# A change to a kernel

A Trainium2 kernel in raw Bass. Each change is traced through the code before it is run; then its result is given, and at the end why.

## The inputs

The reference program's inputs, by name, type and shape:

~~~text
x: float32 [6250, 64]
src: int32 [206250]
dst: int32 [206250]
edge_attr_16: float32 [206250, 16]
edge_attr_32: float32 [206250, 32]
L0_gnn_W1: float32 [80, 64]
L0_gnn_b1: float32 [64]
L0_gnn_Wres: float32 [64, 64]
L0_gnn_bres: float32 [64]
L1_gnn_Wq0: float32 [64, 64]
L1_gnn_bq0: float32 [64]
L1_gnn_Wk0: float32 [64, 64]
L1_gnn_bk0: float32 [64]
L1_gnn_Wv0: float32 [64, 64]
L1_gnn_bv0: float32 [64]
L1_gnn_We0: float32 [32, 64]
L1_gnn_Ws0: float32 [64, 64]
L1_gnn_bs0: float32 [64]
L1_gnn_Wq1: float32 [64, 64]
L1_gnn_bq1: float32 [64]
L1_gnn_Wk1: float32 [64, 64]
L1_gnn_bk1: float32 [64]
L1_gnn_Wv1: float32 [64, 64]
L1_gnn_bv1: float32 [64]
L1_gnn_We1: float32 [32, 64]
L1_gnn_Ws1: float32 [64, 64]
L1_gnn_bs1: float32 [64]
L1_gnn_Wq2: float32 [64, 64]
L1_gnn_bq2: float32 [64]
L1_gnn_Wk2: float32 [64, 64]
L1_gnn_bk2: float32 [64]
L1_gnn_Wv2: float32 [64, 64]
L1_gnn_bv2: float32 [64]
L1_gnn_We2: float32 [32, 64]
L1_gnn_Ws2: float32 [64, 64]
L1_gnn_bs2: float32 [64]
L1_gnn_prelu_a: float32 []
~~~

## The kernel

This version passes the check below. Parts that the changes do not touch are left out, as marked.

~~~python
import numpy as np
from contextlib import ExitStack
import concourse.bass as bass
from concourse import mybir
F32 = mybir.dt.float32
I32 = mybir.dt.int32
I16 = mybir.dt.int16
BF16 = mybir.dt.bfloat16
ALU = mybir.AluOpType
ACT = mybir.ActivationFunctionType
AX = mybir.AxisListType
BIG = 2.0 ** 99
EPS = 1e-5
T = 8
BE = 128 * T
BIAS = 6
W = 42
# ... lines 18 to 51 left out
def build(nc, z, a, ctx):
    B, NCOL, NT, SM = z.blocks, z.nc, z.tiles, z.smax
# ... lines 54 to 56 left out
    PIECE = [QUADS // 3, QUADS // 3, QUADS - 2 * (QUADS // 3)]
# ... lines 58 to 101 left out
    fl, flf = scratch(1, 2, B, I32), scratch(1, 2, B)
    wi, wf = scratch(1, 2, B, I32), scratch(1, 4, B)
    pe_, n3 = scratch(1, 4, B + 1), scratch(1, 2, SM)
# ... lines 105 to 108 left out
    dwide = Gall[:, 0:B * T].bitcast(I32)
    dnarrow = Gall[:, B * T:B * T + B * T // 2].bitcast(I16)
    srcT = sb("srcT", [128, 4 * KG])
    kb = sb("kb", [128, 128], I16)
    oh = [sb(f"oh{u}", [128, PIECE[2], 128]) for u in range(3)]
# ... lines 114 to 122 left out
    O = [sb(f"O{u}", [128, T, W]) for u in range(3)]
    Ob = [sb(f"Ob{u}", [128, T, W], BF16) for u in range(3)]
# ... lines 125 to 127 left out
    vj = [sb(f"vj{u}", [128, T, 64]) for u in range(3)]
    vals = [sb(f"vals{u}", [128, T, 66]) for u in range(3)]
    al = [sb(f"al{u}", [128, 2 * T]) for u in range(3)]
    tb = [sb(f"tb{u}", [16, 128]) for u in range(3)]
# ... lines 132 to 134 left out
    cont = [sb(f"cont{u}", [128, 1]) for u in range(3)]
# ... lines 136 to 140 left out
    X = sb("X", [W, 2, T + 1])
    Mm = sb("Mm", [W, 2])
    Mb = sb("Mb", [W, 8], BF16)
    d1 = sb("d1", [128, T, 2])
    df = sb("df", [W, 2])
    fb = [sb(f"fb{u}", [W, 66]) for u in range(3)]
    dd = sb("dd", [128, T, 2])
    pEall = pb("pE", [128, 3 * 512])
    pE = [pEall[:, 512 * u:512 * u + 512] for u in range(3)]
# ... lines 150 to 172 left out
    D16 = dram("D16", [B, BE], I16)
# ... lines 174 to 191 left out
    HB = B // 2
# ... lines 193 to 200 left out
    def sync_setup(e):
# ... lines 202 to 219 left out
        e.dma_start(pra[:, :], a["prelu"].rearrange("(a m) -> a m", a=1).to_broadcast([128, 1])).then_inc(s_w, 16)
    def scalar_setup(e):
# ... lines 222 to 224 left out
        e.activation(hT[64:128, :], ident[64:128, 64:65].to_broadcast([64, NCOL]), ACT.Copy).then_inc(su_A, 1)
        e.activation(acc[:, :], ones[0:66, 0:1].to_broadcast([66, NCOL]), ACT.Copy, scale=0.0).then_inc(su_A, 1)
# ... lines 227 to 241 left out
    def vector_setup(e):
# ... lines 243 to 254 left out
        e.tensor_scalar(wi[:, 1, :], wf[:, 0, :], 1.0 / W, None, ALU.mult).then_inc(su_V, 1)
# ... lines 256 to 258 left out
        e.scalar_tensor_tensor(wf[:, 0, :], wf[:, 1, :], -float(W), wf[:, 0, :], ALU.mult, ALU.add).then_inc(su_V, 1)
# ... lines 260 to 267 left out
        e.tensor_tensor(pe_[:, 0, 0:B], wf[:, 1, :], wf[:, 3, :], ALU.add).then_inc(su_V, 1)
        e.wait_ge(su_V, pSV["windows"])
        e.tensor_tensor(pe_[:, 0, 0:B], pe_[:, 0, 0:B], wf[:, 2, :], ALU.subtract).then_inc(su_V, 1)
        e.wait_ge(su_V, pSV["fix"])
        e.tensor_scalar(pe_[:, 0, 0:B], pe_[:, 0, 0:B], 1.0, None, ALU.add).then_inc(su_V, 1)
        e.wait_ge(su_V, pSV["windows1"])
        e.tensor_tensor_scan(pe_[:, 1, 1:B + 1], pe_[:, 3, 0:B], pe_[:, 0, 0:B], 0.0,
                             ALU.mult, ALU.add).then_inc(su_V, 1)
        e.wait_ge(su_V, pSV["scan"])
        e.scalar_tensor_tensor(pe_[:, 2, 0:B], pe_[:, 1, 0:B], -float(W), flf[:, 0, :],
                               ALU.mult, ALU.add).then_inc(su_V, 1)
        e.wait_ge(su_V, pSV["delta"])
        e.tensor_tensor(pe_[:, 0, 0:B - 1], pe_[:, 2, 1:B], pe_[:, 2, 0:B - 1], ALU.subtract).then_inc(su_V, 1)
        e.wait_ge(su_V, pSV["step"])
        e.memset(pe_[:, 0, B - 1:B], 0.0).then_inc(su_V, 1)
# ... lines 283 to 286 left out
        for k in range(2):
            e.tensor_scalar(cmp_[0:HB, k, :], iof[0:HB, :], pcol[0:HB, 0, k:k + 1], None,
                            ALU.is_ge).then_inc(su_V, 1)
            e.tensor_scalar(dlh[0:HB, k, :], ones[0:HB, :], pcol[0:HB, 1, k:k + 1], None,
                            ALU.mult).then_inc(su_V, 1)
        e.wait_ge(su_P, pSP["g1"])
        e.wait_ge(su_V, pSV["f0"])
        e.scalar_tensor_tensor(bf[:, :], iof[:, :], float(W), pG[:, 0:SM], ALU.mult, ALU.add).then_inc(su_V, 1)
        e.wait_ge(su_V, pSV["base"])
        e.tensor_scalar(bf[:, :], bf[:, :], f0[:, 0:1], idle, ALU.add, ALU.min).then_inc(su_V, 1)
        e.tensor_scalar(cmp_[:, 0, :], pS[:, 0:SM], float(B), idle, ALU.is_ge, ALU.mult).then_inc(su_V, 1)
# ... lines 298 to 301 left out
        e.tensor_scalar(tbl[:, :, 0], pS[:, 0:SM], float(B - 1), None, ALU.min).then_inc(su_V, 1)
        e.tensor_scalar(n3[:, 0, :], iof[0:1, :], 3.0, 4.0 + z.peel, ALU.mult, ALU.add).then_inc(su_V, 1)
        e.wait_ge(su_V, pSV["n0"])
        e.tensor_scalar(n3[:, 0, :], n3[:, 0, :], pe_[:, 1, B:B + 1], None, ALU.is_le).then_inc(su_V, 1)
        e.wait_ge(su_V, pSV["n1"])
        e.tensor_reduce(n3[:, 1, 0:1], n3[:, 0, :], AX.X, ALU.add).then_inc(su_V, 1)
# ... lines 308 to 319 left out
        e.tensor_scalar(pmf[:, 1:2], pmf[:, 0:1], float(W), -float(W), ALU.is_ge, ALU.mult).then_inc(su_V, 1)
        e.tensor_scalar(pmf[:, 2:3], pmf[:, 0:1], 2.0 * W, -float(W), ALU.is_ge, ALU.mult).then_inc(su_V, 1)
# ... lines 322 to 325 left out
        e.tensor_scalar(cmp_[:, 1, 0:W + 1], iof[:, 0:W + 1], 3.0, None, ALU.mult).then_inc(su_V, 1)
# ... lines 327 to 329 left out
        e.tensor_reduce(pmf[:, 4:5], cmp_[:, 1, 0:W + 1], AX.X, ALU.add).then_inc(su_V, 1)
# ... lines 331 to 335 left out
        for k, q in enumerate(order_q):
# ... lines 337 to 339 left out
            e.tensor_scalar(pQd[:, k:k + m], iof[:, q:q + m], 128.0, None, ALU.mult).then_inc(su_V, 1)
# ... lines 341 to 346 left out
        for u in range(3):
            e.memset(flg[u][:, :], 0.0).then_inc(su_V, 1)
            e.memset(vals[u][:, :, 64:66], 1.0).then_inc(su_V, 1)
    def tensor_setup(e):
        e.wait_ge(su_V, pSV["step0"])
        e.wait_ge(su_G, pSG["iota"])
        for k in range(2):
            e.matmul(pQ[0:HB, k:k + 1], pe_[:, 1, 1 + k:B + 1:2], ones[0:1, 0:1],
                     start=True, stop=True).then_inc(su_P, 1)
            e.matmul(pQ[0:HB, 2 + k:3 + k], pe_[:, 0, k:B:2], ones[0:1, 0:1],
# ... lines 357 to 366 left out
    key_hi = vj[0][0:KG, :, :].rearrange("p j c -> p (j c)").bitcast(I32)
    key_lo = vj[1][0:KG, :, :].rearrange("p j c -> p (j c)").bitcast(I32)
    key_n = vj[2][0:KG, 0:4, :].rearrange("p j c -> p (j c)").bitcast(I16)
# ... lines 370 to 392 left out
    def node_phase(name, kind, w, H, kv, qt):
# ... lines 394 to 396 left out
        tables = kind != "last"
# ... lines 398 to 419 left out
        col_bank = (pE[2], pY)
        kv_bank = (pE[0], pE[1])
        q_bank = (pQ, pE[0] if kv is None else pE[2])
# ... lines 423 to 453 left out
        pV, pP, pA, pG_ = place(oV), place(oP), place(oA), place(oG)
# ... lines 455 to 486 left out
        def columns_P(e, c):
# ... lines 488 to 491 left out
            if c >= 2:
                e.wait_ge(own["A"], pA["col", c - 2])
# ... lines 494 to 501 left out
        def rows_P(e, c):
            e.wait_ge(own["A"], pA["col", c])
            if c >= 2:
                e.wait_ge(own["A"], pA["ev", c - 2])
# ... lines 506 to 509 left out
        def query_P(e, c):
            e.wait_ge(own["A"], pA["col", c])
            if c >= 2:
                e.wait_ge(own["A"], pA["sk", c - 2])
# ... lines 514 to 542 left out
                             col_bank[c % 2][0:64, 0:128 * tiles_of[c]], func).then_inc(own["A"], 1)
# ... lines 544 to 555 left out
        def query_A(e, c):
# ... lines 557 to 565 left out
            e.wait_ge(own["A"], pA["qf", c])
            e.activation(stq[:, g, 0:m, 0:64], stg[:, g, 0:m, :], ACT.Copy).then_inc(own["A"], 1)
        def sync(e, between=None):
            if kv is not None:
                for c in range(NG):
                    e.wait_ge(own["A"], pA["ev", c])
# ... lines 572 to 599 left out
        def fold_V_ops(e, c):
# ... lines 601 to 610 left out
            e.tensor_tensor(
                val.rearrange("p t (h c) -> p t h c", h=H), pr[:, :, 0:64].rearrange("p t (h c) -> p t h c", h=H),
                den.unsqueeze(3).to_broadcast([128, m, H, 64 // H]), ALU.mult).then_inc(own["V"], 1)
            e.wait_ge(own["V"], pV["avg", c])
            e.tensor_tensor(val, val, skip, ALU.add).then_inc(own["V"], 1)
            e.wait_ge(own["V"], pV["val", c])
            if kind == "mean":
                e.scalar_tensor_tensor(xr, val, 0.0, xr, ALU.max, ALU.add).then_inc(own["V"], 1)
            elif kind == "last":
                e.tensor_tensor(xr, xr, val, ALU.add).then_inc(own["V"], 1)
            else:
                e.tensor_scalar(skip, val, 0.0, pra[:, 0:1], ALU.min, ALU.mult).then_inc(own["V"], 1)
                e.wait_ge(own["V"], pV["neg", c])
                e.scalar_tensor_tensor(val, val, 0.0, skip, ALU.max, ALU.add).then_inc(own["V"], 1)
        def norm_V_ops(e, n, fo):
            ts = slice(4 * fo[0], min(4 * fo[-1] + 4, NT))
            wide = [st[:, k, ts].unsqueeze(2).to_broadcast([128, ts.stop - ts.start, 64]) for k in range(4)]
            if folds:
                e.wait_ge(own["V"], pV[end_V, fo[-1]])
            e.tensor_reduce(st[:, 0, ts], XR[:, ts, :], AX.X, ALU.add).then_inc(own["V"], 1)
            e.wait_ge(own["V"], pV["sum", n])
            e.tensor_scalar(st[:, 0, ts], st[:, 0, ts], 1.0 / 64, None, ALU.mult).then_inc(own["V"], 1)
            e.wait_ge(own["V"], pV["mean", n])
            e.tensor_tensor(WK[:, ts, :], XR[:, ts, :], wide[0], ALU.subtract).then_inc(own["V"], 1)
            e.wait_ge(own["V"], pV["cen", n])
            e.tensor_tensor(SQ[:, ts, :], WK[:, ts, :], WK[:, ts, :], ALU.mult).then_inc(own["V"], 1)
            e.wait_ge(own["V"], pV["sq", n])
            e.tensor_reduce(st[:, 1, ts], SQ[:, ts, :], AX.X, ALU.add).then_inc(own["V"], 1)
            e.wait_ge(own["V"], pV["ssq", n])
            e.tensor_scalar(st[:, 1, ts], st[:, 1, ts], 1.0 / 64, EPS, ALU.mult, ALU.add).then_inc(own["V"], 1)
            e.wait_ge(own["A"], pA["std", n])
            e.reciprocal(st[:, 3, ts], st[:, 2, ts]).then_inc(own["V"], 1)
            e.wait_ge(own["V"], pV["rstd", n])
            e.tensor_tensor(WK[:, ts, :], WK[:, ts, :], wide[3], ALU.mult).then_inc(own["V"], 1)
        def query_V(e, c):
            g, m4 = c % SL, tiles_of[c]
            hi, lo, mi = (stq[:, g, 0:m4, 64 * k:64 * k + 64] for k in range(3))
            rr = rq[:, c % 2, 0:m4, :]
            e.wait_ge(own["A"], pA["hi", c])
            e.tensor_tensor(rr, stg[:, g, 0:m4, :], hi, ALU.subtract).then_inc(own["V"], 1)
            e.wait_ge(own["V"], pV["rr", c])
            e.tensor_copy(mi, rr).then_inc(own["V"], 1)
            e.wait_ge(own["V"], pV["mi", c])
            e.tensor_tensor(lo, rr, mi, ALU.subtract).then_inc(own["V"], 1)
        done = {k: (own[k], len(o)) for k, o in zip("VPAG", (oV, oP, oA, oG))}
        part_end = [pV[end_V, c1 - 1] if folds else 0 for c0, c1 in parts]
        return dict(V=vector, P=tensor, A=scalar, G=pool, S=sync, done=done,
                    kv_tables=list(zip(s_kv, kv_stored)), q_tables=list(zip(s_qt, qt_stored)),
                    parts=[(own["V"], v) for v in part_end])
    spare = sem("spare")
    def edge_pass(name, kind, l, heads, qtab, kvtab, eat):
        H, C = heads, 64 // heads
        scale = 1.0 / float(np.sqrt(np.float32(C)))
        att = kind == "att"
        AR = 64 + H
# ... lines 666 to 675 stand in the diff
                "V": ["C acc", "Z src", "Z O", "Z OT"],
                "P": ["A e", "B agg7", "A q"],
                "A": ["A relu"],
            }
        FULL = "ZABCD" if att else "ZABC"
        DRAIN = ("ABCD", "BCD", "CD", "D") if att else ("ABC", "BC", "C")
        lead = {"Z": 2, "A": 1, "B": 0, "C": -1, "D": -2}
        prog = {k: sem(f"{name}_{k}") for k in "VPA"}
        s_i = [sem(f"{name}_i{u}") for u in range(3)]
        s_e = [sem(f"{name}_e{u}") for u in range(3)]
        s_l = [sem(f"{name}_l{u}") for u in range(3)]
        s_g = [sem(f"{name}_g{u}") for u in range(3)] if att else None
        s_d = None if att else [sem(f"{name}_d{u}") for u in range(3)]
        s_f = sem(f"{name}_first_db") if att else None
        stage = {k: {o[2:]: o[0] for o in order[k]} for k in order}
        pos = {k: {o[2:]: n for n, o in enumerate(order[k])} for k in order}
        K = {k: len(order[k]) for k in order}
        NL = 6 if att else 1
        first_pick = 2 + z.peel
        pick_slot = first_pick % 3
        s_k = sem(f"{name}_k") if att else None
        sel_V = sem(f"{name}_sel") if att else None
        sums = [pSumY, pSumY, pSumY] if att else [pG, pQ, pY]
        columns = pIo if att else ioW[:, :]
        def val(k, o, s):
            t4 = s + (BIAS - lead[stage[k][o]])
            return t4.times(3 * K[k], 0) + (t4.c % 3) * K[k] + pos[k][o] + 1
        def after(e, k, o, s):
            e.wait_ge(prog[k], val(k, o, s))
        def opening(s):
            return isinstance(s.i, int) and s.c <= 1
        def hold(e):
            e.sem_inc(spare, 1)
# ... lines 709 to 726 left out
        def v_O(e, s):
# ... lines 728 to 730 left out
            return e.scalar_tensor_tensor(
                O[u][:, :, :], sdn[u][:, T:2 * T].unsqueeze(2).to_broadcast([128, T, W]),
                bf[:, bass.ds(s.value(), 1)],
                columns.unsqueeze(1).to_broadcast([128, T, W]), ALU.subtract, ALU.is_equal)
# ... lines 735 to 748 left out
        def v_cont(e, s):
            u, before = s.slot, (s - 1).slot
            if isinstance(s.i, int) and s.i == 0 and s.c == 0:
                return e.memset(cont[u][:, :], 0.0)
            return e.tensor_scalar(cont[u][:, :], sdn[before][:, 2 * T - 1:2 * T],
                                   bf[:, bass.ds(s.value(), 1)], None, ALU.is_equal)
        def sel_at(s, k):
            return s.times(5, k + 1 - 5 * (first_pick // 3))
        def v_sel(e, s, inc, n):
            u = s.slot
            to = G[u][:, LAST, :]
            e.tensor_scalar(quarter[:, :], sdn[u][:, LAST:T], 7, 3, ALU.logical_shift_right,
                            ALU.bitwise_and).then_inc(sel_V, 1)
            e.wait_ge(sel_V, sel_at(s, 0))
            e.tensor_tensor(msk[:, :], ioq[:, :], quarter[:, :].to_broadcast([128, 4]),
                            ALU.is_equal).then_inc(sel_V, 1)
            e.wait_ge(sel_V, sel_at(s, 1))
            after(e, "P", "gp", s - 1)
            e.tensor_scalar(to, pPick[:, 0, :], msk[:, 0:1], None, ALU.mult).then_inc(sel_V, 1)
            for k in range(1, 4):
                e.wait_ge(sel_V, sel_at(s, k + 1))
                i = e.scalar_tensor_tensor(to, pPick[:, k, :], msk[:, k:k + 1], to, ALU.mult, ALU.add)
                if k < 3:
                    i.then_inc(sel_V, 1)
            i.then_inc(inc, n)
        def v_oh(e, s):
            k = (s.slot - pick_slot) % 3
            m, f = PIECE[k], FROM[k]
            if k == 0:
                e.wait_ge(s_k, s.times(16, 16 * (2 - first_pick // 3)))
            return e.scalar_tensor_tensor(
                oh[s.slot][:, 0:m, :], kb[:, :].unsqueeze(1).to_broadcast([128, m, 128]), prow[:, 0:1],
                pQd[:, f:f + m].unsqueeze(2).to_broadcast([128, m, 128]), ALU.subtract, ALU.is_equal)
        def v_kj(e, s):
            u = s.slot
# ... lines 784 to 795 stand in the diff
            after(e, "P", "q", s)
            return e.tensor_tensor(kj[:, :, :], kj[:, :, :], pQ[:, :].rearrange("p (j c) -> p j c", c=64), ALU.mult)
        def v_alpha(e, s):
            u = s.slot
            after(e, "V", "prod", s)
            return e.tensor_reduce(al[u][:, 0:H * T].rearrange("p (h j) -> p j h", h=H),
                                   kj[:, :, :].rearrange("p j (h c) -> p j h c", h=H), AX.X, ALU.add)
        def v_flag(e, s):
            u = s.slot
            after(e, "A", "tb", s)
            return e.tensor_tensor(flg[u][0:H * T, 1:128], tb[u][0:H * T, 0:127], tb[u][0:H * T, 1:128],
                                   ALU.subtract)
        def v_scan(e, s):
            u = s.slot
            if opening(s):
                after(e, "V", "flag", s)
            after(e, "P", "aT", s)
            return e.tensor_tensor_scan(Fs[0:H * T, :], flg[u][0:H * T, :], pAT[0:H * T, :], -BIG, ALU.add, ALU.max)
        def masked(e, s, out):
            return e.tensor_tensor(out, pFb[:, 0:H * T].rearrange("p (h j) -> p j h", h=H),
                                   lm[s.slot][:, :].unsqueeze(2).to_broadcast([128, T, H]), ALU.mult)
        def v_fhi(e, s):
            after(e, "P", "Fb", s)
            return masked(e, s, fw[s.slot][:, :, 0:H])
        def v_fm(e, s):
            return masked(e, s, fm[:, :, 0:H])
        def v_flo(e, s):
            u = s.slot
            after(e, "V", "fm", s)
            return e.tensor_tensor(fw[u][:, :, H:2 * H], fm[:, :, 0:H], fw[u][:, :, 0:H], ALU.subtract)
        pmn = pMn[:, 0:(T + 1) * 3 * H].rearrange("p (j h) -> p j h", h=3 * H)
        pme = pMe[:, 0:T * 3 * H].rearrange("p (j h) -> p j h", h=3 * H)
        def v_cr(e, s):
            u = s.slot
            return e.tensor_scalar(cr[:, 0:3 * H], pme[:, T - 1, :], cont[u][:, 0:1], None, ALU.mult)
        def v_X(e, s):
            after(e, "P", "Mn", s)
            return e.tensor_reduce(X[:, 0:H, :], pmn.rearrange("p j (k h) -> p h j k", h=H), AX.X, ALU.add)
        def v_Mhi(e, s):
            after(e, "V", "X", s)
            return e.tensor_reduce(Mb[:, 0:H], X[:, 0:H, :], AX.X, ALU.max)
        def v_Mm(e, s):
            return e.tensor_reduce(Mm[:, 0:H], X[:, 0:H, :], AX.X, ALU.max)
        def v_Mlo(e, s):
            after(e, "V", "Mm", s)
            return e.tensor_tensor(Mb[:, H:2 * H], Mm[:, 0:H], Mb[:, 0:H], ALU.subtract)
        def v_df(e, s):
            return e.tensor_tensor(df[:, 0:H], X[:, 0:H, T], Mm[:, 0:H], ALU.subtract)
        def v_d1(e, s):
            u = s.slot
            return e.tensor_tensor(d1[:, :, 0:H], al[u][:, 0:H * T].rearrange("p (h j) -> p j h", h=H),
                                   pme[:, :, 0:H], ALU.subtract)
# ... lines 848 to 862 stand in the diff
                                  skip_runtime_bounds_check_because=clipped)
        def block_of(e, s):
            return nc.values_load(tbl[0:1, bass.ds(s.value(), 1), 0], [e.engine], min_val=0, max_val=B - 1,
                                  skip_runtime_bounds_check_because=clipped)
        def place_of(e, s):
            _, (b, base) = nc.values_load_multi_w_load_instructions(
                tbl[0:1, bass.ds(s.value(), 1), :], [e.engine], min_val=0, max_val=z.idle,
                skip_runtime_bounds_check_because=clipped)
            return nc.s_assert_within(b, 0, B - 1, skip_runtime_bounds_check_because=clipped), base
        base_of = {}
        def v_facc(e, s, fac=pFac, preset=False):
            if not preset:
                base_of[s.c] = base_at(e, s)
                after(e, "P", "aT", s + 3)
            c = acc[0:AR, bass.ds(base_of[s.c], 1)]
            return e.tensor_scalar(c, c, fac[0:AR, :], None, ALU.mult)
        def v_sum(e, s, out):
            c = acc[0:AR, bass.ds(base_of[s.c], W)]
            return e.tensor_tensor(c, c, out[0:AR, 0:W], ALU.add)
        def v_acc(e, s):
            if att:
                after(e, "V", "facc", s)
            else:
                base_of[s.c] = base_at(e, s)
                after(e, "V", "acc", s - 1)
                after(e, "P", "agg7", s)
            c = acc[0:AR, bass.ds(base_of[s.c], W)]
            return e.tensor_tensor(c, c, sums[s.slot][0:AR, 0:W], ALU.add)
        def p_e0(e, s):
            u = s.slot
            ge16(e, s_e, 1, s)
            if att:
                if isinstance(s.i, int) and s.c == 1:
                    after(e, "V", "vj", s - 1)
                    hold(e)
                return edges(e, u, 0)
            return e.matmul(pE[u][:, :], ea[u][:, 0:128], bd16[:, :], start=True, stop=False)
# ... lines 900 to 908 left out
        def p_OT(e, s, m):
            u = s.slot
            if m == 0:
                after(e, "A", "Ob", s)
                hold(e)
            return e.transpose(pOT[:, 128 * m:128 * m + 128], Ob[u][:, m, :, :].rearrange("p a b -> p (a b)"), idb[:, :])
        def p_q(e, s, j):
# ... lines 916 to 927 left out
            out = pQ if att else pE[u]
# ... lines 929 to 942 left out
        def p_Mn(e, s, j):
            u = s.slot
            if j == 0:
                after(e, "A", "Ob", s)
# ... lines 947 to 949 left out
            lhs = cmb[:, :] if j == T else Ob[u][:, j, :]
            rhs = cr[:, 0:3 * H] if j == T else fw[u][:, j, 0:3 * H]
            return e.matmul(pmn[:, j, :], lhs, rhs, start=False, stop=j == T)
        def p_Me(e, s, j):
            u = s.slot
            if j == 0:
                after(e, "V", "Mlo", s)
# ... lines 957 to 959 left out
        def p_agg(e, s, j, out=None):
# ... lines 961 to 964 left out
            return e.matmul(out[0:AR, 0:W], vals[u][:, j, 0:AR], O[u][:, j, :], start=j == 0, stop=j == T - 1)
        def p_gp(e, s):
            k = (s.slot - pick_slot) % 3
            after(e, "V", "oh", s)
            hold(e)
            if k == 0 and picks(s):
                after(e, "V", "sel", s)
                hold(e)
            for n in range(PIECE[k]):
                q = order_q[FROM[k] + n]
                m = min(4, NT - 4 * q)
                p = e.matmul(pG[:, 0:128 * m], oh[s.slot][:, n, :],
                             KVS[:, 4 * q:4 * q + m, :].rearrange("p t c -> p (t c)"),
                             start=k == 0 and n == 0, stop=k == 2 and n == PIECE[k] - 1)
            return p
        def p_fac(e, s, fac=pFac):
            return e.matmul(fac[0:AR, :], fb[s.slot][:, 0:AR], e0[0:W, :], start=True, stop=True)
        def a_tb(e, s):
            u = s.slot
            rows_for(e, s)
            return e.activation(tb[u][0:H * T, :], dr[u][0:H * T, :], ACT.Identity, scale=BIG)
        def a_lb(e, s):
            u = s.slot
            after(e, "V", "O", s)
            return e.activation(fw[u][:, :, 2 * H:3 * H], lm[u][:, :].unsqueeze(2).to_broadcast([128, T, H]),
                                ACT.Copy, scale=BIG)
        def a_Ob(e, s):
            u = s.slot
            return e.activation(Ob[u][:, :, :], O[u][:, :, :], ACT.Copy)
        def a_fb(e, s):
            after(e, "V", "df", s)
            return e.activation(
                fb[s.slot][:, 0:64].rearrange("p (h c) -> p h c", h=H),
                df[:, 0:H].unsqueeze(2).to_broadcast([W, H, C]), ACT.Exp, scale=scale)
        def a_fbw(e, s):
            return e.activation(fb[s.slot][:, 64:64 + H], df[:, 0:H], ACT.Exp, scale=scale)
# ... lines 1001 to 1008 stand in the diff
            return e.activation(vals[u][:, :, 0:64], pE[u][:, :].rearrange("p (j c) -> p j c", c=64), ACT.Relu)
        dV, dP, dA = (sem(f"{name}_drain_{k}") for k in "VPA") if att else (None, None, None)
        TAIL = z.tail
        HT = -(-TAIL // 4)
        TT = 4 * HT
        nV = place(["sel0", "kj0", "vj0", "flag0", "fhi1", "fm1", "flo1", "cr1", "prod0", "alpha0", "d1_2", "d_2",
                    "X1", "Mhi1", "Mm1", "Mlo1", "df1", "scan0", "vals2", "O0", "cr0", "d1_1", "d_1",
                    "fhi0", "fm0", "flo0", "vals1", "X0", "Mhi0", "Mm0", "Mlo0", "df0", "facc3", "acc3",
                    "d1_0", "d_0", "vals0", "facc2", "acc2", "facc1", "acc1", "facc0", "acc0"])
        nP = place(["Fb1", "q0", "Mn1", "aT0", "agg3", "Me1", "Fb0", "Mn0", "agg2", "Me0", "agg1", "fac0", "agg0"])
        nA = place(["tb0", "lb0", "w2", "fb1", "fbw1", "Ob0", "w1", "fb0", "fbw0", "w0"])
        bank = {3: pG, 2: pE[2], 1: pE[0], 0: pE[1]}
        fac_at = {k: bank[k][0:66, 64:65] for k in (3, 2, 1)}
        def vector_drain(e, n):
            s0 = At(n, 2 + z.peel)
            s1, s2, s3 = s0 - 1, s0 - 2, s0 - 3
            for s in (s3, s2, s1, s0):
                base_of[s.c] = base_at(e, s)
            after(e, "V", "scan", s1)
            full = first_pick // 3
            e.wait_ge(s_g[s0.slot], s0.times(16 * (T - 1), 16 * (min(TAIL, T - 1) + full)))
            if TAIL == T:
                v_sel(e, s0, dV, 1)
                e.wait_ge(dV, nV["sel0"])
            else:
                e.sem_inc(dV, 1)
# ... lines 1035 to 1040 stand in the diff
            e.wait_ge(dA, nA["tb0"])
            flags(e, s0).then_inc(dV, 1)
            e.wait_ge(dP, nP["Fb1"])
            masked(e, s1, fw[s1.slot][:, :, 0:H]).then_inc(dV, 1)
            masked(e, s1, fm[:, :, 0:H]).then_inc(dV, 1)
            e.wait_ge(dV, nV["fm1"])
            split_flo(e, s1).then_inc(dV, 1)
            v_cr(e, s1).then_inc(dV, 1)
            e.wait_ge(dV, nV["kj0"])
            e.wait_ge(dP, nP["q0"])
            e.tensor_tensor(kj[:, 0:TT, :], kj[:, 0:TT, :],
                            pQ[:, 0:64 * TT].rearrange("p (j c) -> p j c", c=64), ALU.mult).then_inc(dV, 1)
            e.wait_ge(dV, nV["prod0"])
            e.tensor_reduce(al[s0.slot][:, 0:H * T].rearrange("p (h j) -> p j h", h=H)[:, 0:TT, :],
                            kj[:, 0:TT, :].rearrange("p j (h c) -> p j h c", h=H), AX.X, ALU.add).then_inc(dV, 1)
            v_d1(e, s2).then_inc(dV, 1)
            e.wait_ge(dV, nV["d1_2"])
            minus(e).then_inc(dV, 1)
            e.wait_ge(dP, nP["Mn1"])
            maxima(e, s1, "1")
            e.wait_ge(dV, nV["flag0"])
            e.wait_ge(dP, nP["aT0"])
            e.tensor_tensor_scan(Fs[0:H * T, :], flg[s0.slot][0:H * T, :], pAT[0:H * T, :], -BIG,
                                 ALU.add, ALU.max).then_inc(dV, 1)
            e.wait_ge(dA, nA["w2"])
            weigh(e, s2).then_inc(dV, 1)
            e.wait_ge(dP, nP["agg3"])
            one_hot(e, s0).then_inc(dV, 1)
            e.wait_ge(dP, nP["Me1"])
            v_cr(e, s0).then_inc(dV, 1)
            v_d1(e, s1).then_inc(dV, 1)
            e.wait_ge(dV, nV["d1_1"])
            minus(e).then_inc(dV, 1)
# ... lines 1074 to 1083 left out
            v_facc(e, s3, fac_at[3], preset=True).then_inc(dV, 1)
            e.wait_ge(dV, nV["facc3"])
            v_sum(e, s3, bank[3]).then_inc(dV, 1)
# ... lines 1087 to 1110 left out
        def weigh_tail(e, s):
            u = s.slot
            return e.tensor_tensor(
                vals[u][:, 0:TT, 0:64].rearrange("p j (h c) -> p j h c", h=H),
                vj[u][:, 0:TT, :].rearrange("p j (h c) -> p j h c", h=H),
                vals[u][:, 0:TT, 64:64 + H].unsqueeze(3).to_broadcast([128, TT, H, C]), ALU.mult)
# ... lines 1117 to 1119 left out
        def minus(e):
            return e.tensor_tensor(dd[:, :, 0:H], d1[:, :, 0:H], pme[:, :, H:2 * H], ALU.subtract)
        def flags(e, s):
            u = s.slot
            return e.tensor_tensor(flg[u][0:H * T, 1:128], tb[u][0:H * T, 0:127], tb[u][0:H * T, 1:128],
                                   ALU.subtract)
        def one_hot(e, s):
            u = s.slot
            return e.scalar_tensor_tensor(
                O[u][:, :, :], sdn[u][:, T:2 * T].unsqueeze(2).to_broadcast([128, T, W]),
                bf[:, bass.ds(s.value(), 1)],
                ioW[:, :].unsqueeze(1).to_broadcast([128, T, W]), ALU.subtract, ALU.is_equal)
        def weigh(e, s):
            u = s.slot
            return e.tensor_tensor(
                vals[u][:, :, 0:64].rearrange("p j (h c) -> p j h c", h=H),
                vj[u][:, :, :].rearrange("p j (h c) -> p j h c", h=H),
                vals[u][:, :, 64:64 + H].unsqueeze(3).to_broadcast([128, T, H, C]), ALU.mult)
        def maxima(e, s, k):
            e.tensor_reduce(X[:, 0:H, :], pmn.rearrange("p j (k h) -> p h j k", h=H), AX.X, ALU.add).then_inc(dV, 1)
            e.wait_ge(dV, nV["X" + k])
            v_Mm_hi(e).then_inc(dV, 1)
            v_Mm(e, s).then_inc(dV, 1)
            e.wait_ge(dV, nV["Mm" + k])
            e.tensor_tensor(Mb[:, H:2 * H], Mm[:, 0:H], Mb[:, 0:H], ALU.subtract).then_inc(dV, 1)
            v_df(e, s).then_inc(dV, 1)
        def v_Mm_hi(e):
            return e.tensor_reduce(Mb[:, 0:H], X[:, 0:H, :], AX.X, ALU.max)
        def tensor_drain(e, n):
            s0 = At(n, 2 + z.peel)
            s1, s2, s3 = s0 - 1, s0 - 2, s0 - 3
            after(e, "V", "scan", s1)
            hold(e)
            e.transpose(pFb[:, 0:H * T], Fs[0:H * T, :], ident[0:H * T, 0:H * T]).then_inc(dP, 1)
            for j in range(TT - 1):
                p_q(e, s0, j)
            p_q(e, s0, TT - 1).then_inc(dP, 1)
# ... lines 1157 to 1162 stand in the diff
            p_Mc(e, s1)
            after(e, "A", "Ob", s1)
            hold(e)
            e.wait_ge(dV, nV["cr1"])
            hold(e)
            maxes(e, s1).then_inc(dP, 1)
            e.wait_ge(dV, nV["alpha0"])
            hold(e)
            e.transpose(pAT[0:H * T, :], al[s0.slot][:, 0:H * T], ident[:, :]).then_inc(dP, 1)
            for j in range(4, T - 1):
                p_agg(e, s3, j, bank[3])
            p_agg(e, s3, T - 1, bank[3]).then_inc(dP, 1)
            e.wait_ge(dV, nV["Mlo1"])
            hold(e)
            spread(e, s1).then_inc(dP, 1)
            e.wait_ge(dV, nV["scan0"])
            hold(e)
            e.transpose(pFb[:, 0:H * T], Fs[0:H * T, :], ident[0:H * T, 0:H * T]).then_inc(dP, 1)
            p_Mc(e, s0)
            e.wait_ge(dV, nV["vals2"])
            hold(e)
            p_fac(e, s2, fac_at[2])
            for j in range(4):
                p_agg(e, s2, j, bank[2])
            e.wait_ge(dA, nA["Ob0"])
            hold(e)
            e.wait_ge(dV, nV["flo0"])
            hold(e)
            maxes(e, s0).then_inc(dP, 1)
            for j in range(4, T - 1):
                p_agg(e, s2, j, bank[2])
            p_agg(e, s2, T - 1, bank[2]).then_inc(dP, 1)
# ... lines 1195 to 1208 left out
            for j in range(TT - 1):
                e.matmul(bank[0][0:AR, 0:W], vals[s0.slot][:, j, 0:AR], O[s0.slot][:, j, :], start=j == 0, stop=False)
            e.matmul(bank[0][0:AR, 0:W], vals[s0.slot][:, TT - 1, 0:AR], O[s0.slot][:, TT - 1, :],
# ... lines 1212 to 1214 left out
        def maxes(e, s):
            u = s.slot
            for j in range(T):
                e.matmul(pmn[:, j, :], Ob[u][:, j, :], fw[u][:, j, 0:3 * H], start=False, stop=False)
# ... lines 1219 to 1224 left out
        def scalar_drain(e, n):
# ... lines 1226 to 1229 left out
            e.activation(fw[s0.slot][:, :, 2 * H:3 * H], lm[s0.slot][:, :].unsqueeze(2).to_broadcast([128, T, H]),
                         ACT.Copy, scale=BIG).then_inc(dA, 1)
# ... lines 1232 to 1247 left out
        def factor(e, s):
            return e.activation(
                fb[s.slot][:, 0:64].rearrange("p (h c) -> p h c", h=H),
                df[:, 0:H].unsqueeze(2).to_broadcast([W, H, C]), ACT.Exp, scale=scale)
        def missing(e, k, t, first, last):
            t4 = t + BIAS
            n, m = pos[k][first], pos[k][last] + 1
            e.wait_ge(prog[k], t4.times(3 * K[k], 0) + t4.c % 3 * K[k] + n)
            e.sem_inc(prog[k], m - n)
        def made(s):
            return not isinstance(s.i, int) or s.c >= first_pick - 3
        def vector_step(e, t, on):
            pV = prog["V"]
            zt, at, bt, ct, dt = t + 2, t + 1, t, t - 1, t - 2
            if not att:
                if "C" in on:
                    v_acc(e, ct).then_inc(pV, 1)
                else:
                    missing(e, "V", t, "acc", "acc")
                if "Z" in on:
# ... lines 1268 to 1270 left out
                else:
                    missing(e, "V", t, "src", "OT")
                return
            if "A" in on:
# ... lines 1275 to 1278 left out
            else:
                missing(e, "V", t, "sel", "vj")
            if "B" in on:
# ... lines 1282 to 1285 left out
            else:
                missing(e, "V", t, "fhi", "cr")
            if "Z" in on:
                v_OT(e, zt).then_inc(pV, 1)
            else:
                missing(e, "V", t, "OT", "OT")
            if "A" in on:
                v_prod(e, at).then_inc(pV, 1)
                v_alpha(e, at).then_inc(pV, 1)
            else:
                missing(e, "V", t, "prod", "alpha")
            if "C" in on:
                if "B" not in on:
                    after(e, "P", "Me", ct)
                v_d1(e, ct).then_inc(pV, 1)
                v_d(e, ct).then_inc(pV, 1)
            else:
                missing(e, "V", t, "d1", "d")
            if "Z" in on:
                v_cont(e, zt).then_inc(pV, 1)
                v_last(e, zt).then_inc(pV, 1)
            else:
                missing(e, "V", t, "cont", "last")
            if "A" in on:
                v_flag(e, at).then_inc(pV, 1)
                v_O(e, at).then_inc(pV, 1)
            else:
                missing(e, "V", t, "flag", "O")
            if made(zt):
                v_oh(e, zt).then_inc(pV, 1)
            else:
                missing(e, "V", t, "oh", "oh")
            if "B" in on:
                v_X(e, bt).then_inc(pV, 1)
                v_Mhi(e, bt).then_inc(pV, 1)
                v_Mm(e, bt).then_inc(pV, 1)
                v_Mlo(e, bt).then_inc(pV, 1)
                if "A" not in on:
                    after(e, "A", "fbw", bt - 1)
# ... lines 1325 to 1334 stand in the diff
                if "C" not in on:
                    after(e, "V", "acc", dt - 1)
                v_facc(e, dt, pFacY).then_inc(pV, 1)
                v_acc(e, dt).then_inc(pV, 1)
            else:
                missing(e, "V", t, "facc", "acc")
            if "A" in on:
                v_scan(e, at).then_inc(pV, 1)
            else:
                missing(e, "V", t, "scan", "scan")
        def tensor_step(e, t, on):
            pP = prog["P"]
            zt, at, bt, dt = t + 2, t + 1, t, t - 2
            if not att:
                if "A" in on:
                    p_e0(e, at).then_inc(pP, 1)
                else:
                    missing(e, "P", t, "e", "e")
                if "B" in on:
                    for j in range(T - 1):
                        p_agg(e, bt, j)
                    p_agg(e, bt, T - 1).then_inc(pP, 1)
                else:
                    missing(e, "P", t, "agg7", "agg7")
                if "A" in on:
                    for j in range(T - 1):
                        p_q(e, at, j)
                    p_q(e, at, T - 1).then_inc(pP, 1)
                else:
                    missing(e, "P", t, "q", "q")
                return
            if "B" in on:
                p_Fb(e, bt).then_inc(pP, 1)
            else:
                missing(e, "P", t, "Fb", "Fb")
            if "A" in on:
                for j in range(T - 1):
                    p_q(e, at, j)
                p_q(e, at, T - 1).then_inc(pP, 1)
            else:
                missing(e, "P", t, "q", "q")
# ... lines 1376 to 1381 stand in the diff
                p_agg(e, dt, T - 1).then_inc(pP, 1)
            else:
                missing(e, "P", t, "agg7", "agg7")
            if "B" in on:
                p_Mc(e, bt)
                for j in range(T):
                    p_Mn(e, bt, j)
                p_Mn(e, bt, T).then_inc(pP, 1)
            else:
                missing(e, "P", t, "Mn", "Mn")
            if "Z" in on:
                p_e0(e, zt)
                p_e1(e, zt).then_inc(pP, 1)
            else:
                missing(e, "P", t, "e", "e")
            if "A" in on:
                p_aT(e, at).then_inc(pP, 1)
            else:
                missing(e, "P", t, "aT", "aT")
            if made(at):
                p_gp(e, at).then_inc(pP, 1)
            else:
                missing(e, "P", t, "gp", "gp")
            if "B" in on:
                for j in range(T - 1):
                    p_Me(e, bt, j)
                p_Me(e, bt, T - 1).then_inc(pP, 1)
            else:
                missing(e, "P", t, "Me", "Me")
        def scalar_step(e, t, on):
            pA = prog["A"]
            at, bt, ct = t + 1, t, t - 1
            if "A" in on:
                a_tb(e, at).then_inc(pA, 1)
            else:
                missing(e, "A", t, "tb", "tb")
# ... lines 1418 to 1426 stand in the diff
            else:
                missing(e, "A", t, "lb", "Ob")
            if "B" in on:
                a_fb(e, bt).then_inc(pA, 1)
                a_fbw(e, bt).then_inc(pA, 1)
            else:
                missing(e, "A", t, "fb", "fbw")
        def scalar_mean(e, begin):
            for s, v in begin:
                e.wait_ge(s, v)
            e.sem_inc(prog["A"], (BIAS - 2) * K["A"])
            n = count_of(e)
            missing(e, "A", At(0, -2), "relu", "relu")
            for c in range(3):
                load_db(e, At(0, c), block_of(e, At(0, c)))
            for c in range(3, 3 + z.peel):
                load_db(e, At(0, c), block_of(e, At(0, c)))
                a_relu(e, At(0, c - 3)).then_inc(prog["A"], 1)
            with e.Fori(0, n) as i:
                for c in range(3 + z.peel, 6 + z.peel):
                    load_db(e, At(i, c), block_of(e, At(i, c)))
                    a_relu(e, At(i, c - 3)).then_inc(prog["A"], 1)
            for c in range(z.peel, 3 + z.peel):
                a_relu(e, At(n, c)).then_inc(prog["A"], 1)
            missing(e, "A", At(n, 2 + z.peel), "relu", "relu")
            missing(e, "A", At(n, 3 + z.peel), "relu", "relu")
            e.wait_ge(prog["A"], val_end("A", n))
            hold(e)
        def count_of(e):
            return e.value_load(ntr[0:1, 0:1], min_val=(B - 3 - z.peel) // 3, max_val=(SM - 3 - z.peel) // 3)
        def val_end(k, n):
            return n * (3 * K[k]) + (BIAS + (5 if att else 4) + z.peel) * K[k]
        def vector(e, begin):
            for s, v in begin:
                e.wait_ge(s, v)
            e.sem_inc(prog["V"], (BIAS - 2) * K["V"])
            n = count_of(e)
            vector_step(e, At(0, -2), "Z")
# ... lines 1465 to 1475 left out
            for c, on in enumerate(DRAIN, 1 + z.peel):
                vector_step(e, At(n, c), on)
            e.wait_ge(prog["V"], val_end("V", n))
            hold(e)
        def tensor(e, begin):
# ... lines 1481 to 1484 left out
            tensor_step(e, At(0, -2), "Z")
# ... lines 1486 to 1496 left out
            for c, on in enumerate(DRAIN, 1 + z.peel):
                tensor_step(e, At(n, c), on)
            e.wait_ge(prog["P"], val_end("P", n))
            hold(e)
        def scalar(e, begin):
            for s, v in begin:
                e.wait_ge(s, v)
            e.sem_inc(prog["A"], (BIAS - 2) * K["A"])
            n = count_of(e)
            scalar_step(e, At(0, -2), "Z")
# ... lines 1507 to 1517 left out
            for c, on in enumerate(DRAIN, 1 + z.peel):
                scalar_step(e, At(n, c), on)
# ... lines 1520 to 1523 left out
        def load_ids(e, s, b=None):
            u = s.slot
            b = block_of(e, s) if b is None else b
            if att and not fresh(s):
                after(e, "V", "O", s - 3)
                hold(e)
            elif not fresh(s):
                after(e, "V", "O", s - 3)
# ... lines 1532 to 1539 left out
        def load_db(e, s, b):
# ... lines 1541 to 1544 left out
            e.dma_start(db[u][:, :], D16[bass.ds(b, 1), :].to_broadcast([128, T * 128])).then_inc(
# ... lines 1546 to 1551 left out
        def load_keys(e, s):
            if not (isinstance(s.i, int) and s.c == first_pick):
                after(e, "V", "oh", s - 4)
                hold(e)
            e.dma_start(kb[:, :], K16[bass.ds(s.value(), 1), :].to_broadcast([128, 128])).then_inc(s_k, 16)
# ... lines 1557 to 1600 left out
        def sync(e, ready):
# ... lines 1602 to 1614 left out
            if att:
                after(e, "V", "oh", At(n, 1 + z.peel))
                hold(e)
                e.dma_start(kb[:, :], K16[0:1, :].to_broadcast([128, 128])).then_inc(s_k, 16)
# ... lines 1619 to 1632 left out
        def gathers(e, s, tiles=T):
# ... lines 1634 to 1636 left out
            for j in range(min(tiles, T - 1) if picks(s) else tiles):
                if isinstance(s.i, int):
                    if j == 0 and not fresh(s):
                        after(e, "V", "vj", s - 3)
# ... lines 1641 to 1659 left out
        return dict(V=vector, P=tensor, A=scalar if att else scalar_mean, S=sync, E=sync_edges, G=pool if att else pool_ids)
# ... lines 1661 to 1664 left out
    for l in range(3):
        H = 2 if l < 2 else 1
# ... lines 1667 to 1669 left out
        else:
            att_end.append(node_phase("end2", "last", 0, H, None, None))
    before = [mean_end, att_end[0], att_end[1]]
# ... lines 1673 to 1716 left out
    def _(e):
# ... lines 1718 to 1722 left out
        e.memset(df[:, :], 0.0).then_inc(fold_V, 1)
        mean_end["V"](e, [(fold_V, 1)], vector_keys)
        for l in range(3):
            e.memset(Mb[:, :], BIG).then_inc(Mb_V, 1)
            att_pass[l]["V"](e, [before[l]["done"]["G"], before[l]["done"]["V"], (Mb_V, l + 1), (bfp_V, 1)])
            e.memset(df[:, :], 0.0).then_inc(fold_V, 1)
# ... lines 1729 to 1738 left out
def layout(x, src, dst, edge_attr_16, edge_attr_32, z):
# ... lines 1740 to 1748 left out
    s3 = s.reshape(z.blocks, T, 128)
# ... lines 1750 to 1752 left out
    out["sdn"] = np.ascontiguousarray(np.concatenate([s3, d3, nx], axis=1).transpose(0, 2, 1))
# ... lines 1754 to 1787 left out
~~~

## The check

Each version is built for the chip and then run in the instruction-level simulator with its race detector on. The run must end, and the outputs must be finite and agree with the reference within bounds. A version can fail by a data race, a semaphore race, a deadlock, NaN or inf, wrong values, a read of memory that it has not written, or a refusal by the build. The simulator fills memory that was never written with NaN and refuses most reads of bytes that still belong to an earlier tile. The race detector takes semaphore waits and drains, with what follows from them, as order. Queue order serves between TensorE's matmuls and transposes, except in the row-tile case below; on another engine it does not order a compute instruction's write after an earlier compute instruction's read, whatever the distance. It also counts as data races, when nothing orders them, two engines on one PSUM bank and 32-partition quadrant, reads included; two matmuls from different row tiles of one tiling mode into one bank and quadrant; and two Pool instructions in which different Q7 cores both read or both write the same 16 partitions, the cores being counted from each operand's start partition. A wait on an engine's compute instruction covers its earlier compute instructions. Most reads of SBUF or PSUM bytes last written under another tensor's name are refused, padding included.

## Change 1, to the kernel above

~~~diff
--- before.py
+++ after.py
@@ -666,10 +666,10 @@
         if att:
             order = {
                 "V": ["A sel", "A kj", "A vj", "B fhi", "B fm", "B flo", "B cr", "Z OT", "A prod", "A alpha", "C d1", "C d",
-                      "Z cont", "Z last", "A flag", "A O", "Z oh", "B X", "B Mhi", "B Mm", "B Mlo", "B df", "C vals",
+                      "Z cont", "Z last", "A flag", "A O", "Z oh", "B X", "B Mhi", "B Mm", "B Mlo", "B df",
                       "D facc", "D acc", "A scan"],
                 "P": ["B Fb", "A q", "D agg7", "B Mn", "Z e", "A aT", "A gp", "B Me"],
-                "A": ["A tb", "C w", "C wide", "A lb", "A Ob", "B fb", "B fbw"],
+                "A": ["A tb", "C w", "C vals", "A lb", "A Ob", "B fb", "B fbw"],
             }
         else:
             order = {
@@ -784,12 +784,12 @@
             rows_landed(e, s)
             if picks(s):
                 after(e, "V", "sel", s)
-            after(e, "V", "vals", s - 3)
             if opening(s):
                 after(e, "P", "e", s)
             return e.tensor_tensor(kj[:, :, :].rearrange("p (h x j) c -> p h x j c", h=2, x=2), G[u][:, :, 0:64].rearrange("p (h x j) c -> p h x j c", h=2, x=2), pEtiles[u], ALU.add)
         def v_vj(e, s):
             u = s.slot
+            after(e, "A", "vals", s - 3)
             return e.tensor_tensor(vj[u][:, :, :].rearrange("p (h x j) c -> p h x j c", h=2, x=2), G[u][:, :, 64:128].rearrange("p (h x j) c -> p h x j c", h=2, x=2), pEtiles[u], ALU.add)
         def v_prod(e, s):
             after(e, "V", "kj", s)
@@ -848,15 +848,6 @@
         def v_d(e, s):
             after(e, "V", "d1", s)
             return e.tensor_tensor(dd[:, :, 0:H], d1[:, :, 0:H], pme[:, :, H:2 * H], ALU.subtract)
-        def weights(s):
-            return pE[(s + 1).slot][:, 0:H * T].rearrange("p (j h) -> p j h", h=H)
-        def v_vals(e, s):
-            u = s.slot
-            after(e, "A", "wide", s)
-            return e.tensor_tensor(
-                vals[u][:, :, 0:64].rearrange("p j (h c) -> p j h c", h=H),
-                vj[u][:, :, :].rearrange("p j (h c) -> p j h c", h=H),
-                weights(s).unsqueeze(3).to_broadcast([128, T, H, C]), ALU.mult)
         clipped = "the setup clips every entry of the table to this range"
         def base_at(e, s):
             return nc.values_load(tbl[0:1, bass.ds(s.value(), 1), 1], [e.engine], min_val=0, max_val=z.idle,
@@ -1001,8 +992,14 @@
         def a_w(e, s):
             u = s.slot
             return e.activation(vals[u][:, :, 64:64 + H], dd[:, :, 0:H], ACT.Exp, scale=scale)
-        def a_wide(e, s):
-            return e.activation(weights(s), dd[:, :, 0:H], ACT.Exp, scale=scale)
+        def a_vals(e, s):
+            u = s.slot
+            after(e, "A", "w", s)
+            for j in range(T):
+                for h in range(H):
+                    i = e.activation(vals[u][:, j, C * h:C * h + C], vj[u][:, j, C * h:C * h + C], ACT.Identity,
+                                     scale=vals[u][:, j, 64 + h:65 + h])
+            return i
         def a_relu(e, s):
             u = s.slot
             after(e, "P", "q", s)
@@ -1035,6 +1032,7 @@
             e.tensor_tensor(kj[:, 0:TT, :].rearrange("p (h x j) c -> p h x j c", h=HT, x=2),
                             G[s0.slot][:, 0:TT, 0:64].rearrange("p (h x j) c -> p h x j c", h=HT, x=2),
                             pEtiles[s0.slot][:, 0:HT], ALU.add).then_inc(dV, 1)
+            after(e, "A", "vals", s3)
             e.tensor_tensor(vj[s0.slot][:, 0:TT, :].rearrange("p (h x j) c -> p h x j c", h=HT, x=2),
                             G[s0.slot][:, 0:TT, 64:128].rearrange("p (h x j) c -> p h x j c", h=HT, x=2),
                             pEtiles[s0.slot][:, 0:HT], ALU.add).then_inc(dV, 1)
@@ -1157,6 +1155,8 @@
             if TAIL == T:
                 e.wait_ge(dV, nV["sel0"])
                 hold(e)
+            after(e, "A", "vals", s3)
+            hold(e)
             p_fac(e, s3, fac_at[3])
             for j in range(4):
                 p_agg(e, s3, j, bank[3])
@@ -1325,10 +1325,6 @@
                 v_df(e, bt).then_inc(pV, 1)
             else:
                 missing(e, "V", t, "X", "df")
-            if "C" in on:
-                v_vals(e, ct).then_inc(pV, 1)
-            else:
-                missing(e, "V", t, "vals", "vals")
             if "D" in on:
                 if "A" not in on:
                     after(e, "P", "agg7", dt)
@@ -1376,6 +1372,8 @@
             if "D" in on:
                 after(e, "V", "acc", dt - 1)
                 hold(e)
+                after(e, "A", "vals", dt)
+                hold(e)
                 p_fac(e, dt, pFacY)
                 for j in range(T - 1):
                     p_agg(e, dt, j)
@@ -1418,9 +1416,9 @@
             if "C" in on:
                 after(e, "V", "d", ct)
                 a_w(e, ct).then_inc(pA, 1)
-                a_wide(e, ct).then_inc(pA, 1)
-            else:
-                missing(e, "A", t, "w", "wide")
+                a_vals(e, ct).then_inc(pA, 1)
+            else:
+                missing(e, "A", t, "w", "vals")
             if "A" in on:
                 a_lb(e, at).then_inc(pA, 1)
                 a_Ob(e, at).then_inc(pA, 1)
~~~

### Trace

1. Hunks in diff order.
 - Order lists: V loses "C vals"; A's "C wide" becomes "C vals".
 - `v_kj`/`v_vj`: the wait on V `vals` at s-3 leaves `v_kj`; a wait on A `vals` at s-3 enters `v_vj`.
 - `weights` and `v_vals` go, and with them a use of pE[(s+1).slot].
 - `a_wide` becomes `a_vals`: T*H activations from vj[u] to vals[u], with scale from vals[u] columns 64+h.
 - `vector_drain`: wait on A `vals` of s3 before the vj write.
 - `tensor_drain`: the same wait before `p_fac(e, s3, ...)`.
 - `vector_step`: the vals block and its `missing` go.
 - `tensor_step`: wait on A `vals` of dt before `p_fac`.
 - `scalar_step`: `a_vals` replaces `a_wide`, with a matching `missing`.

2. Counts. K["A"] stays 7 (tb, w, vals, lb, Ob, fb, fbw). K["V"] falls by one, and `val`, `missing` and `val_end` all use `K`, the first two also `pos`. When C is off, `missing(e, "A", t, "w", "vals")` has n=1, m=3 and adds 2, matching the two increments of the live branch. V goes from "X".."df" straight to "facc".."acc", adjacent in the new list. The counts agree.

3. First trip of the new wait. `v_vj` for s=0 runs at step -1 and waits on A `vals` for s=-3. Lead C is -1, so t4 = -3+6+1 = 4 and the target is 4*7+2+1 = 31. A starts with `(BIAS - 2) * K["A"]` = 28, and step -2 with "Z" adds 7 through `missing`, reaching 35. The wait is met. For s=3 at step 2 it needs vals(0), which A makes at step 1.

4. Is there a cycle? V vj at step t waits for A vals of step t-1. That waits for V d of step t-1, which needs P Me of step t-2. P agg at step t waits for A vals of step t-1. Every edge points to an earlier step, or back along a queue. No deadlock arises.

5. `a_vals` itself. H=2 gives C=32, with columns 0:32 and 32:64; H=1 gives C=64. The sixteen (or eight) outputs are disjoint, and none touches column 64+h. The scale operand is [128,1] fp32 in SBUF; the Trainium skill (ScalarE: Activation LUTs) allows a per-partition pointer scale. Its writer is `a_w` on the same engine, so a wait is needed: `after(e, "A", "w", s)` supplies it. The last activation alone increments, and by the check a wait on it covers the earlier ones. `ACT.Identity` already serves in `a_tb`. The value is vj*exp(scale*dd), as before.

6. Does A read vj after V wrote it? `after(e, "V", "d", ct)` sits in `scalar_step` ahead of `a_w`; d(s) at step s+1 is later on V than vj(s) at step s-1. Yes. The overwrite vj(s+3) waits for A vals(s). Both directions close.

7. Does A overwrite vals[u] while P still reads it for agg(s-3)? w(s) and vals(s) run at step s+1; agg(s-3) is at step s-1. In V's step s-1, facc does `after(e, "P", "aT", s + 3)`, which is P's aT of the same step, after agg7 in P's order. A's wait on V d at step s+1 covers that facc. Closed.

8. Does P read vals only after A writes it? agg(dt) at step t has `after(e, "A", "vals", dt)` with `hold(e)` before `p_fac`, and A made vals(dt) at step t-1. Closed.

9. The removed wait in `v_kj` covered all V work up to vals of the previous step. What did it protect? `kj` is one buffer: alpha(s-1) reads it at step s-2, and kj(s) writes it at step s-1. Queue order does not serve on Vector. After alpha in step s-2, `v_Mlo` has `after(e, "V", "Mm", s)`; Mm comes after alpha, so that wait covers alpha and lies before kj(s) in the stream. Where B is off, `missing(e, "V", t, "X", "df")` waits for the count before X, which includes alpha. Covered without the removed line.

10. The same wait also covered df(t-1) and Mlo(t-1), readers of X, Mm and Mb, before X, Mhi and Mm are rewritten at step t. In step t, `v_flo` waits for fm and `v_d` waits for d1, both of step t and both before X. They cover all of step t-1. The d1 buffer, read by d at t-1, is covered by `v_Mlo` of t-1. Closed.

11. The removed `v_vals` carried V's wait on A wide(ct). That held `dd`, a single buffer: A reads it in w, and V rewrites it in the next d. Now V's d at step t+1 follows vj of at=t+2, which waits for A vals(t-1), and ct of step t is t-1. So w of step t has finished before d writes. In the drain the new wait on A vals(s3) precedes the vj write, and `minus(e)` for d_2 comes later; d_1 follows `weigh(e, s2)`, which waits for w2.

12. A drain step such as "BCD" through `vector_step` has no A stage, so no vj wait stands before d. Would that expose dd? `vector_drain` covers s0 through s3 entirely (sel0 to acc0 in `nV`), starting where vals(s3) is the last one made in the loop. That indicates the attention pass takes `vector_drain`. The call is in left-out lines 1465 to 1475, so this cannot be confirmed directly.

13. Other V accesses near the removed block. facc(dt) reads and writes acc columns after acc(dt-1): `v_d` waits for d1 of the same step, later than acc of the previous step. scan reads flg: Mlo's wait on Mm covers flag, and the opening has its own wait. df against A's fb of the previous step: `v_flag` waits for A tb(at), later on A than fbw of the previous step. All stand.

14. pE. The removed code took away an Activation write and a Vector read of pE[(s+1).slot], so no new bank pair appears; `a_vals` works in SBUF only. Does P's next e(s) still wait for vj(s-3)? At step s-2, P waits for V acc of dt-1, made at step s-3, after vj(s-3) of step s-4. For s=3 at step 1, D is off, but Mn waits for A Ob(1), which follows lb(1) and V O(1) of step 0. That covers vj(0) of step -1.

15. Drain. V's kj0 write follows `after(e, "V", "scan", s1)`, which covers alpha(s1). P's agg of s3 gets its own A wait, necessary because V scan no longer implies vals. `weigh` for s2 and s1 and `weigh_tail` for s0 stay on V, with O, vals and w as before. The drain is consistent.

16. Weighing. The riskiest new access is V's d overwriting `dd` after the V wait on A wide disappeared; `after(e, "A", "vals", s - 3)` in `v_vj` and its twin in `vector_drain` close it. The lost self-wait in `v_kj` is replaced by the wait in `v_Mlo`. No fault was found in the printed lines; the residue is the left-out drain dispatch. The forecast is that the version passes.

Verdict before the run: it passes the check (chance of passing: 88 in 100).

### Result

The version passed the check. It also gave the right result on a Trainium2 chip.

## Why change 1 passed

A near version failed with a data race:

~~~text
RaceCondition: Single-core race (core 0)
WRITE(vj0) without proper synchronization with prior op READ(vj0) which is Activation instruction #4900, but this WRITE is only synchronized with Activation instructions through #4898.
Prior Instruction I-3788 : ACT Activation wait:S[a0_A]>=R[Activation_tmp_3785] out=[dt.float32@vals0_set:[[528, 128], [1, 32]]] in=[dt.float32@vj0_set:[[512, 128], [1, 32]], 0, dt.float32@vals0_set+64:[[528, 128], [1, 1]], 0] func=ActivationFunctionType.Identity 
[cut]
~~~

From that version to this one:

~~~diff
--- before.py
+++ after.py
@@ -1033,4 +1033,5 @@
                             G[s0.slot][:, 0:TT, 0:64].rearrange("p (h x j) c -> p h x j c", h=HT, x=2),
                             pEtiles[s0.slot][:, 0:HT], ALU.add).then_inc(dV, 1)
+            after(e, "A", "vals", s3)
             e.tensor_tensor(vj[s0.slot][:, 0:TT, :].rearrange("p (h x j) c -> p h x j c", h=HT, x=2),
                             G[s0.slot][:, 0:TT, 64:128].rearrange("p (h x j) c -> p h x j c", h=HT, x=2),
~~~

The easiest place to break was the tail. `vector_drain` writes `vj[s0.slot]`, the same buffer as s3's, since s3 is s0 - 3 and there are three slots. `a_vals` now reads that buffer on Activation.

Before the change the reader was `v_vals` on Vector. "C vals" stood before "A scan" in the V list, and the step that runs scan(s1) also runs vals(s3). So `after(e, "V", "scan", s1)` at the head of the drain covered the read.

With `a_vals` on Activation, that wait gives only what Vector itself waited for. In that step this includes `after(e, "A", "tb", s)` in `v_flag`, which precedes w and vals in the A list. The line `after(e, "A", "vals", s3)` supplies the missing order.

The near version lacks exactly that line. Its message names READ(vj0) by an Identity activation with scale at vals0+64 and a wait on `a0_A`: the first activation of `a_vals`. Vector is ordered through #4898 and the read is #4900, which fits tb, w, first vals in turn. The writing instruction is cut, but the loop's `v_vj` has its own wait on A `vals` in both versions, and the one line that removes the race stands before the drain's vj write.

The deciding rule comes from the check: order between engines needs a wait that covers the earlier read.

The trace in hindsight. The forecast was right. Steps 6 and 11 decided it: step 6 closes vj in the loop, and step 11 places the drain's wait before the vj write. Step 16 names that line but credits it with guarding `dd`. The near run shows it also guards vj, which no step argues in full for the drain.

Step 4 is false: "Every edge points to an earlier step, or back along a queue". A vals of step t-1 waits for V d of the same step t-1, on another queue. The chain still descends to P Me of step t-2, so no cycle follows.

Step 12 rested on left-out lines. The near run supports it: adding one line inside `vector_drain` removes the race, so that function runs.

To carry over. When a read moves to another engine, check each later overwrite of its buffer, in the unrolled drain as well as the loop, for a wait that relied on the old engine's order.
